# A change to a kernel

A Trainium2 kernel in raw Bass. Each change is traced through the code before it is run; then its result is given, and at the end why.

## The inputs

From the reference program:

~~~python
kernel_name = 'mk_seq_postln_d1_jaxref_r4_2d740a'
_drawn_inputs = setup_inputs
def setup_inputs(seed: int=0):
    np.random.seed(seed)
    _w = jnp.asarray
    def _L0_attn_setup():
        import jax, jax.numpy as jnp
        import numpy as np
        B, T, C = (2, 512, 512)
        NH, NKV, HD = (16, 8, 64)
        SOFTCAP = 50.0
        ROPE_BASE = 10000.0
        def _rotate_half(x):
            x1, x2 = (x[..., :x.shape[-1] // 2], x[..., x.shape[-1] // 2:])
            return jnp.concatenate((-x2, x1), axis=-1)
        def _rope_cos_sin(t, head_dim, dtype):
            inv_freq = 1.0 / ROPE_BASE ** (jnp.arange(0, head_dim, 2, dtype=jnp.int32).astype(jnp.float32) / head_dim)
            pos = jnp.arange(t, dtype=jnp.float32)
            freqs = pos[:, None] * inv_freq[None, :]
            emb = jnp.concatenate((freqs, freqs), axis=-1)
            return (jnp.cos(emb).astype(dtype)[None, None], jnp.sin(emb).astype(dtype)[None, None])
        key = jax.random.key(seed)
        ks = jax.random.split(key, 5)
        s = 0.02
        return {'X': jax.random.normal(ks[0], (B, T, C), dtype=jnp.float32), 'Wq': jax.random.normal(ks[1], (C, NH * HD), dtype=jnp.float32) * s, 'Wk': jax.random.normal(ks[2], (C, NKV * HD), dtype=jnp.float32) * s, 'Wv': jax.random.normal(ks[3], (C, NKV * HD), dtype=jnp.float32) * s, 'Wo': jax.random.normal(ks[4], (NH * HD, C), dtype=jnp.float32) * s}
    _L0_attn_in = _L0_attn_setup()
    def _L0_ffn_setup():
        import jax, jax.numpy as jnp
        import numpy as np
        EPS = 1e-07
        def per_token_quant_int8(x, eps=EPS):
            absmax = jnp.max(jnp.abs(x), axis=-1, keepdims=True)
            scale = jnp.maximum(absmax, eps) / 127.0
            q = jnp.clip(jnp.round(x / scale), -128, 127).astype(jnp.int8)
            return (q, scale)
        key = jax.random.key(seed)
        k1, k2, k3, k4 = jax.random.split(key, 4)
        B, S, IN, OUT = (4, 1024, 512, 512)
        x = jax.random.normal(k1, (B, S, IN), dtype=jnp.float32)
        weight = jax.random.randint(k2, (OUT, IN), -127, 128, dtype=jnp.int32).astype(jnp.int8)
        w_scale = jax.random.uniform(k3, (OUT, 1), dtype=jnp.float32) * 0.01 + 0.0001
        bias = jax.random.normal(k4, (OUT,), dtype=jnp.float32)
        return {'x': x, 'weight': weight, 'w_scale': w_scale, 'bias': bias}
    _L0_ffn_in = _L0_ffn_setup()
    _d = {'L0_attn_X': _L0_attn_in['X'], 'L0_attn_Wq': _L0_attn_in['Wq'], 'L0_attn_Wk': _L0_attn_in['Wk'], 'L0_attn_Wv': _L0_attn_in['Wv'], 'L0_attn_Wo': _L0_attn_in['Wo'], 'L0_ffn_weight': _L0_ffn_in['weight'], 'L0_ffn_w_scale': _L0_ffn_in['w_scale'], 'L0_ffn_bias': _L0_ffn_in['bias']}
    _x0 = _d['L0_attn_X']
    _d['L0_attn_X'] = jax.random.normal(jax.random.fold_in(jax.random.key(seed), 1), (4, 1024, 512), dtype=_x0.dtype)
    del _x0
    return _d
def setup_inputs(seed=0):
    import zlib
    import numpy as np
    out = dict(_drawn_inputs(seed))
    spreads = {}
    factors = {'L0_attn_Wq': 8.0, 'L0_attn_Wk': 8.0}
    for name, (base, spread) in spreads.items():
        noise = np.random.default_rng([zlib.crc32(name.encode()), seed]).standard_normal(out[name].shape)
        drawn = base * np.exp(spread * noise) if base else spread * noise
        out[name] = jnp.asarray(drawn.astype(out[name].dtype))
    for name, factor in factors.items():
        out[name] = (out[name] * factor).astype(out[name].dtype)
    return out
~~~

## The kernel

This version passes the check below. Parts that the changes do not touch are left out, as marked.

~~~python
from contextlib import ExitStack
import numpy as np
import concourse.bass as bass
from concourse import mybir
ALU = mybir.AluOpType
ACT = mybir.ActivationFunctionType
F32 = mybir.dt.float32
F32R = mybir.dt.float32r
BF16 = mybir.dt.bfloat16
F16 = mybir.dt.float16
I8 = mybir.dt.int8
I32 = mybir.dt.int32
AX_X = mybir.AxisListType.X
P = 128
NH, NKV, HD = 16, 8, 64
# ... lines 16 to 34 left out
):
    B, T, C = X.shape
    NT = T // P
    KC = C // P
    REP = NH // NKV
    KO = NH * HD // P
    G = 4
    GQ = T // G
    HT = T // 2
    UB = 4
    U = UB * B
    XU = 4
    XW = T // XU
# ... lines 48 to 81 left out
    UW = 3 * 2 * KC * P
    w_scratch = nc.dram_tensor("w_scratch", [P, UB * UW], F32, kind="Internal").ap()
    wv_scratch = nc.dram_tensor("wv_scratch", [P, 2 * KC * C], F32, kind="Internal").ap()
    wo_scratch = nc.dram_tensor("wo_scratch", [P, 2 * KO * C], F32, kind="Internal").ap()
# ... lines 86 to 90 left out
    with ExitStack() as ctx:
# ... lines 92 to 95 left out
        def over(name, base, shape, dt, skip=0):
            return nc.alloc_sbuf_tensor_at(name, shape, dt, offset=place[base] + skip)
        def sem(name):
            return ctx.enter_context(nc.semaphore(name))
        KB = 1024
        xT = sb("xT", [P, 2, KC, T], F32R)
        x_raw = over("x_raw", "xT", [P, KC, T], F32, skip=4 * KC * T)
        v = sb("v", [P, NT, VW], F32R)
# ... lines 104 to 119 stand in the diff
        q16T = over("q16T", "prob_hi", [P, KC, P], BF16, skip=6 * C)
        f16 = over("f16", "prob_hi", [P, C], F16, skip=4 * (T + C))
        work = sb("work", [P, 2, 2, T])
        work_r = over("work_r", "work", [P, 2, 2, T], F32R)
        rows = over("rows", "work", [P, KO * P], F32R)
        y_raw = over("y_raw", "work", [P, YRING, KO, P], F32, skip=4 * KB)
        y_lo = over("y_lo", "work", [P, YRING, KO, P], F32R, skip=4 * KB)
# ... lines 127 to 135 stand in the diff
        sums = over("sums", "x_in", [P, 2, 512], F32)
        table_rows = over("table_rows", "x_in", [P, 2, NT, HD // 2], F32)
        ffn_raw = over("ffn_raw", "x_in", [P, KC, C // 4], I32, skip=2 * KB)
        ffn_wT = sb("ffn_wT", [P, KC, C], BF16)
        div = sb("div", [P, G, P // G])
        ident = over("ident", "div", [P, P], F32)
        inverse = sb("inverse", [P, 2, P // G], F32R)
        spread = sb("spread", [P, P], F32R)
        spread_f32 = over("spread_f32", "prob_hi", [P, P], F32)
# ... lines 145 to 158 left out
        blocks = probs[:, :, :].rearrange("p a (h c) -> p (a h) c", h=2)
# ... lines 160 to 163 left out
        SPREAD_BANK, PV_BANK, PROJ_BANK = 2, 4, 6
        scores = ps[:, 0:4, :].rearrange("p (a h) c -> p a (h c)", a=2)
# ... lines 166 to 172 stand in the diff
        ffn_raw_in = sem("ffn_raw_in")
# ... lines 174 to 186 stand in the diff
        tables_kept = sem("tables_kept")
        const_zero = sem("const_zero")
# ... lines 189 to 192 left out
        wk_loaded = sem("wk_loaded")
        wq_loaded = sem("wq_loaded")
# ... lines 195 to 206 left out
        projected = sem("projected")
# ... lines 208 to 228 left out
        spread_set = sem("spread_set")
# ... lines 230 to 266 left out
        def chunks_upto(m, x):
            return 3 * m + x + 1
# ... lines 269 to 290 left out
        def wait_put(eng, m, x):
            for i in range(2):
                if x == 0:
                    eng.wait_ge(k_put[m % 2][i], k_puts_upto(m))
                else:
                    eng.wait_ge(q_put[m % 2][x - 1][i], q_puts_upto(m))
# ... lines 297 to 321 left out
        def turns(u, *steps):
            return tuple(s + (2, 1, 1)[x] for x, s in enumerate(steps)) if u == UB - 1 else steps
# ... lines 324 to 327 left out
        def group_in(b, g):
            if g <= LAG:
                return None
            j, s = divmod(g - LAG - 1, NS)
# ... lines 332 to 346 stand in the diff
                eng.wait_ge(scored, unit_scored(m - 2))
            if m % UB == 1 and m > 1:
                eng.wait_ge(o_done, rows_upto(m // UB - 1, NT - 1))
            buf = qk[:, m % 2, :, :, :]
            parts = work_r[:, place_of(m, x), :, :].bitcast(F32)
            for i in range(2):
                if x == 0:
                    for half in range(2):
                        src = parts[64 * half + 32 * i:64 * half + 32 * (i + 1)].rearrange("p a t -> p (a t)")
                        eng.dma_start(buf[64 * half:64 * (half + 1), i, 2:4, :].rearrange("p a t -> p (a t)").bitcast(F32),
                                      src.unsqueeze(1).broadcast_to([32, 2, 2 * T])).then_inc(k_put[m % 2][i], 16)
                else:
                    cols = slice((x - 1) * HT, x * HT)
# ... lines 360 to 367 left out
        def _(sp):
# ... lines 369 to 387 left out
            def store_inverse(b, c):
                sp.wait_ge(inverse_lo, divs_upto(b, c))
                for part in range(2):
                    sp.dma_start(r_scratch[part, c].rearrange("(p n) -> p n", p=P),
                                 inverse[:, part, :].bitcast(F32)).then_inc(div_stored[c], 16)
            def load_rows(b, t):
# ... lines 394 to 396 left out
                for part in range(2):
                    r0 = rows_at(t) + REP * part
# ... lines 399 to 419 stand in the diff
                sp.dma_start(w_v[:, :, :, :].rearrange("p w k n -> p (w k n)")[:, cols].bitcast(F32),
                             wv_scratch[:, cols]).then_inc(wv_loaded, 16)
            def put_sums(b, j, c):
# ... lines 423 to 425 left out
                if b >= 1 and (j, c) == (0, 0):
                    for s in range(YRING):
                        sp.wait_ge(y_loaded[s], 2 * ring_upto(b - 1, NT - 1 - (NT - 1 - s) % YRING, YRING))
                    for d in div_loaded:
# ... lines 430 to 467 stand in the diff
                    m = UB * b + u + 1
                    for s in range(2 * NS):
# ... lines 470 to 487 stand in the diff
                            put(sp, *at)
                        if s == turns(u, 0, 0, 12)[2] and m < U:
                            sp.wait_ge(projected, chunks_upto(m, 2))
                            if u == 2 and b + 1 < B:
# ... lines 492 to 500 stand in the diff
                            load_x_turned(b + 1, 3)
                        if u == 2 and b + 1 < B and s == 15:
                            load_wq(m + 1)
                        if u == UB - 1 and s == 11:
                            sp.wait_ge(scored, scores_upto(b, u * 2 * NS + NS - 1))
                            sp.dma_start(wo[:, 0, :, :].rearrange("p k n -> p (k n)").bitcast(F32),
                                         wo_scratch[:, 0:KO * C]).then_inc(wo_hi_loaded, 16)
                        if u == UB - 1 and s == 15:
# ... lines 509 to 521 left out
                sp.dma_start(wo[:, 1, :, :].rearrange("p k n -> p (k n)").bitcast(F32),
                             wo_scratch[:, KO * C:2 * KO * C]).then_inc(wo_lo_loaded, 16)
# ... lines 524 to 533 left out
                for t in range(NT):
# ... lines 535 to 542 left out
                    if t == 1 and b + 1 < B:
# ... lines 544 to 547 left out
                        load_wk(UB * b + UB + 1)
                        load_wq(UB * b + UB + 1)
        @block.tensor
        def _(pe):
            def project(m, x, lo, hi):
                b = m // UB
# ... lines 554 to 567 stand in the diff
                            pe.wait_ge(x1_done, rows_upto(b - 1, NT - 1))
                    elif x == 1:
                        pe.wait_ge(tables_kept, 2)
                products = [(n, k, w, a) for n in range(2) for k in range(KC) for w, a in ((0, 0), (0, 1), (1, 0))]
                for n, k, w, a in products[lo:hi]:
                    half, slot = (n, 0) if x == 0 else (x - 1, 1 + n)
                    mm = nc.tensor.matmul(ps[:, bank + n, :], w_ring[:, slot, w, k, :],
                                          xT[:, a, k, half * HT:(half + 1) * HT],
                                          start=(k == w == a == 0), stop=(k == KC - 1 and w == 1))
                if hi == len(products):
# ... lines 578 to 587 stand in the diff
                    if t == 2:
                        pe.wait_ge(capped, scores_upto(b - 1, NB - 2))
                if t >= (2 if b == 0 else 4):
# ... lines 591 to 596 stand in the diff
                                              start=(k == a == w == 0), stop=(k == KC - 1 and a == 1))
                mm.then_inc(v_summed, 1)
# ... lines 599 to 606 left out
            def score(b, g):
# ... lines 608 to 614 left out
                if g < 2 and b == 0:
                    pe.wait_ge(proj_read, chunks_upto(0, g))
# ... lines 617 to 630 left out
            def weigh(b, g):
# ... lines 632 to 636 left out
                for c, kt, col, q0, w in strips(s):
# ... lines 638 to 642 left out
                    if first and (j, c) < (0, 2) and b == 0:
                        pe.wait_ge(proj_read, chunks_upto(0, 2))
# ... lines 645 to 655 left out
            def spread_rows(b, t):
                if t == 0:
                    pe.wait_ge(spread_ready, 48)
                    if b + 1 == B:
                        pe.wait_ge(proj_read, chunks_upto(U - 1, 2))
# ... lines 661 to 671 left out
            def project_out(b, t, lo, hi):
# ... lines 673 to 676 left out
                if lo == 0:
# ... lines 678 to 684 left out
                    else:
                        pe.wait_ge(proj_read, chunks_upto(U - 1, 2))
# ... lines 687 to 693 left out
            def turn_q(b, t):
                pe.wait_ge(q_done, rows_upto(b, t))
                if t == 0:
                    pe.wait_ge(sums_kept, groups_upto(b, NKV - 1, G - 1))
                for k in range(KC):
                    mm = nc.tensor.transpose(q16_ps[:, k * P:(k + 1) * P], q16[:, k * P:(k + 1) * P], ident16[:, :])
                mm.then_inc(q_turned, 1)
            def linear(b, t):
# ... lines 702 to 704 left out
                if t >= 1:
                    pe.wait_ge(scaled, rows_upto(b, t - 1))
# ... lines 707 to 721 stand in the diff
                    for s in range(2 * NS):
                        g = u * 2 * NS + s
                        if not at_end(b, u, s):
                            score(b, g)
                        for part in range(3):
                            at = chunk_at(b, u, s - part, turns(u, 0, 5, 9))
                            if at and not (b >= 1 and u == 0 and at[1] == 0):
                                project(*at, 8 * part, 8 * part + 8)
# ... lines 730 to 767 left out
                if more:
                    project(m, 0, 8, 16)
                turn_q(b, NT - 1)
                if more:
                    project(m, 0, 16, 24)
                linear(b, NT - 1)
        @block.scalar
        def _(act):
            def split_x(b, u):
# ... lines 777 to 797 stand in the diff
                act.wait_ge(v_summed, rows_upto(b, t))
                if b >= 1 and t == 0:
                    act.wait_ge(pv_done, scores_upto(b - 1, NB - 1))
                nc.scalar.activation(v_high(t), ps[:, v_bank(b, t), :].rearrange("p (j d) -> p j d", j=NKV),
                                     ACT.Copy).then_inc(v_hi_done, 1)
            def keep_tables():
                for n, (table, bank) in enumerate(((cosT, PV_BANK), (sinT, 2))):
                    act.wait_ge(tables_turned, n + 1)
                    nc.scalar.activation(table[:, :], ps[:, bank:bank + 2, :].rearrange("p a c -> p (a c)"),
                                         ACT.Copy).then_inc(tables_kept, 1)
            def round_rope(m, x):
                act.wait_ge(rotated, chunks_upto(m, x))
                place = place_of(m, x)
                nc.scalar.activation(work_r[:, place, 1, :], work[:, place, 0, :], ACT.Copy).then_inc(rope_hi, 1)
# ... lines 812 to 828 left out
            def keep_sums(b, j, c):
# ... lines 830 to 839 left out
                nc.scalar.activation(sums[0:VJ, slot, :], ps[0:VJ, PV_BANK + c % 2, :], ACT.Copy).then_inc(sums_kept, 1)
            def round_y(b, t):
# ... lines 842 to 846 left out
                nc.scalar.activation(y_hi[t % 2][:, :, :], y_raw[:, y_place(t), :, :], ACT.Copy).then_inc(y_hi_done, 1)
# ... lines 848 to 869 left out
                act.dma_start(out_rows[b, t], ffn_tile(t)).then_inc(out_stored[t % FRING], 16)
            def keep_q(b, t):
# ... lines 872 to 899 stand in the diff
                    for s in range(2 * NS):
                        g = u * 2 * NS + s
                        if at := group_in(b, g):
                            keep_sums(b, *at)
                        if at := chunk_at(b, u, s, turns(u, 5, 10, 14)):
                            round_rope(*at)
                        if at_end(b, u, s) or at_end(b, u, s - 1):
                            continue
                        cap(b, g)
# ... lines 909 to 916 stand in the diff
                    for t in range(4):
                        round_v(b + 1, t)
                round_y(b, 0)
                if not more:
                    keep_sums(b, NKV - 1, G - 1)
                if more:
                    round_v(b + 1, 4)
                    round_v(b + 1, 5)
# ... lines 925 to 963 left out
        def _(dve):
            def split_x(b, u):
                dve.wait_ge(xT_hi, parts_upto(b, u))
                cols = slice(u * XW, (u + 1) * XW)
                nc.vector.tensor_tensor(xT[:, 1, :, cols], x_raw[:, :, cols],
                                        xT[:, 0, :, cols].bitcast(F32), ALU.subtract).then_inc(xT_lo, 1)
            def split_v(b, t):
                dve.wait_ge(v_hi_done, rows_upto(b, t))
# ... lines 972 to 991 stand in the diff
                    dve.wait_ge(tables_kept, 2)
                    dve.wait_ge(tables_turned, 2)
                if 3 * m + x >= 2:
                    wait_put(dve, *divmod(3 * m + x - 2, 3))
                if m % UB == 1 and m > 1:
                    dve.wait_ge(o_done, rows_upto(m // UB - 1, NT - 1))
                bank = chunk_bank(m, x)
                turned, crossed = (work[:, place_of(m, x), n, :].rearrange("p (a c) -> p a c", a=2) for n in range(2))
                halves = ps[:, bank:bank + 2, :]
                if x == 0:
                    cos_k, sin_k = (table[:, :].rearrange("p (a c) -> p a c", a=2) for table in (cosT, sinT))
                    nc.vector.tensor_tensor(turned, halves, cos_k, ALU.mult)
                    nc.vector.scalar_tensor_tensor(out=crossed[0:HD], in0=halves[HD:P], scalar=-1.0, in1=sin_k[0:HD],
                                                   op0=ALU.mult, op1=ALU.mult)
                    nc.vector.tensor_tensor(crossed[HD:P], halves[0:HD], sin_k[HD:P], ALU.mult).then_inc(proj_read, 1)
                    dve.wait_ge(proj_read, chunks_upto(m, x))
                    nc.vector.tensor_tensor(turned, turned, crossed, ALU.add).then_inc(rotated, 1)
                else:
                    cols = slice((x - 1) * HT, x * HT)
                    swapped = bass.AP(tensor=halves.tensor, offset=halves.offset + 512,
                                      ap=[[8 * 512, P], [-512, 2], [1, 512]])
                    cos_q, sin_q = (table[:, cols].unsqueeze(1).broadcast_to([P, 2, HT]) for table in (cosT, sinT))
                    nc.vector.tensor_tensor(turned, halves, cos_q, ALU.mult)
                    nc.vector.tensor_tensor(crossed, swapped, sin_q, ALU.mult).then_inc(proj_read, 1)
                    dve.wait_ge(proj_read, chunks_upto(m, x))
                    nc.vector.tensor_tensor(turned[:, 0, :], turned[:, 0, :], crossed[:, 0, :], ALU.subtract)
                    nc.vector.tensor_tensor(turned[:, 1, :], turned[:, 1, :], crossed[:, 1, :],
                                            ALU.add).then_inc(rotated, 1)
            def rope_low(m, x):
                dve.wait_ge(rope_hi, chunks_upto(m, x))
                place = place_of(m, x)
                nc.vector.tensor_tensor(work_r[:, place, 0, :], work[:, place, 0, :],
                                        work_r[:, place, 1, :].bitcast(F32), ALU.subtract).then_inc(rope_lo, 1)
            def round_probs(b, g):
# ... lines 1026 to 1033 left out
                nc.vector.tensor_copy(prob_hi[:, hi_place(g), :], probs[:, prob_place(g), :]).then_inc(rounded, 1)
            def low_probs(b, g):
                dve.wait_ge(rounded, scores_upto(b, g))
                nc.vector.tensor_tensor(prob_lo[:, prob_place(g), :], probs[:, prob_place(g), :],
                                        prob_hi[:, hi_place(g), :].bitcast(F32), ALU.subtract).then_inc(low_done, 1)
# ... lines 1039 to 1041 left out
            def invert(b, c):
# ... lines 1043 to 1050 left out
                nc.vector.tensor_tensor(inverse[:, 1, :], div[:, c, :], inverse[:, 0, :].bitcast(F32),
                                        ALU.subtract).then_inc(inverse_lo, 1)
# ... lines 1053 to 1107 left out
            nc.vector.tensor_copy(spread[0:REP, :], spread_f32[0:REP, :]).then_inc(spread_set, 1)
            dve.wait_ge(const_made, 3)
            nc.vector.tensor_copy(v[:, :, 0:V_LO].rearrange("p t (j e) -> p t j e", e=VJ)[:, :, :, ONE:VJ],
# ... lines 1111 to 1139 stand in the diff
                for u in range(UB):
                    for s in range(2 * NS):
                        g = u * 2 * NS + s
                        if at := chunk_at(b, u, s, turns(u, 3, 8, 12)):
                            rope_read(*at)
                        if (b, u, s) == (B - 1, UB - 1, 16):
# ... lines 1146 to 1196 left out
                if more:
# ... lines 1198 to 1203 stand in the diff
                nc.gpsimd.tensor_tensor(wo[:, 1, rows, :], wo_raw[:, rows, :], wo[:, 0, rows, :].bitcast(F32),
                                        ALU.subtract).then_inc(wo_lo_done, 1)
            def mask(b, g):
# ... lines 1207 to 1210 left out
                for col, n, step in diagonals(g % NS):
                    view = probs[:, prob_place(g), col:col + P]
# ... lines 1213 to 1217 left out
            def split_y(b, t):
                pool.wait_ge(y_hi_done, rows_upto(b, t))
                nc.gpsimd.tensor_tensor(y_lo[:, y_place(t), :, :], y_raw[:, y_place(t), :, :],
                                        y_hi[t % 2][:, :, :].bitcast(F32), ALU.subtract).then_inc(y_lo_done, 1)
# ... lines 1222 to 1247 left out
            for i in (ident, ident16):
                nc.gpsimd.affine_select(out=i[:, :], in_=i[:, :], compare_op=ALU.not_equal, fill=1.0, base=0,
                                        pattern=[[-1, P]], channel_multiplier=1).then_inc(const_made, 1)
            nc.gpsimd.affine_select(out=spread_f32[0:REP, :], in_=spread_f32[0:REP, :], compare_op=ALU.is_ge, fill=0.0,
                                    base=0, pattern=[[1, P]], channel_multiplier=-HD).then_inc(spread_made, 1)
# ... lines 1253 to 1287 stand in the diff
                    inverse_std(b, t - 1, 0, mv1, veps1, rstd1, z_done)
                    if t >= 3:
# ... lines 1290 to 1312 left out
def kernel(**inputs):
# ... lines 1314 to 1318 left out
    X = arrays.pop("L0_attn_X")
    arrays = {"X": X, "X_T": np.ascontiguousarray(X.transpose(0, 2, 1)), **arrays}
    B, T, C = X.shape
# ... lines 1322 to 1328 left out
~~~

## The check

Each version is built for the chip and then run in the instruction-level simulator with its race detector on. The run must end, and the outputs must be finite and agree with the reference within bounds. A version can fail by a data race, a semaphore race, a deadlock, NaN or inf, wrong values, a read of memory that it has not written, or a refusal by the build. The simulator fills memory that was never written with NaN and refuses most reads of bytes that still belong to an earlier tile.

## Change 1, to the kernel above

~~~diff
--- before.py
+++ after.py
@@ -104,16 +104,18 @@
         qk = sb("qk", [P, 2, 2, 4, T], F32R)
         wo = over("wo", "qk", [P, 2, KO, C], F32R, skip=32 * KB)
         wo_raw = over("wo_raw", "qk", [P, KO, C], F32, skip=48 * KB)
-        raw_q = over("raw_q", "qk", [P, KC, NH * HD], F32, skip=32 * KB)
-        raw_k = over("raw_k", "qk", [P, KC, NKV * HD], F32, skip=48 * KB)
-        raw_v = over("raw_v", "qk", [P, KC, NKV * HD], F32, skip=56 * KB)
+        raw_k0 = over("raw_k0", "qk", [P, KC, P], F32)
+        raw_q0 = over("raw_q0", "qk", [P, KC, 2 * P], F32, skip=4 * KB)
         w_ring = sb("w_ring", [P, 4, 2, KC, P], F32R)
+        raw_k1 = over("raw_k1", "w_ring", [P, KC, P], F32, skip=12 * KB)
+        raw_q1 = over("raw_q1", "w_ring", [P, KC, 2 * P], F32, skip=12 * KB)
         w_v = over("w_v", "w_ring", [P, 2, KC, C], F32R)
         w_scale = over("w_scale", "w_ring", [P, C], F32, skip=12 * KB)
         bias = over("bias", "w_ring", [P, C], F32, skip=14 * KB)
         probs = sb("probs", [P, PRING, T])
         prob_lo = over("prob_lo", "probs", [P, PRING, T], F32R)
         w_v0 = over("w_v0", "probs", [P, 2, KC, C], F32R)
+        raw_v = over("raw_v", "probs", [P, KC, C], F32, skip=8 * KB)
         prob_hi = sb("prob_hi", [P, HRING, T], F32R)
         z = over("z", "prob_hi", [P, 2, T], F32)[:, :, 0:C]
         q16 = over("q16", "prob_hi", [P, C], BF16, skip=4 * C)
@@ -127,9 +129,6 @@
         y_hi = [over("y_hi0", "probs", [P, KO, P], F32R, skip=12 * KB),
                 over("y_hi1", "prob_hi", [P, KO, P], F32R, skip=8 * KB)]
         tables = over("tables", "work", [P, 2, NT, 4, HD // 2], F32)
-        stages = [w_ring[:, 0:3, :, :, :]] + [
-            over(f"w_stage{n}", base, [P, 3, 2, KC, P], F32R, skip=skip)[:, :, :, :, :]
-            for n, base, skip in ((1, "qk", 0), (2, "qk", 12 * KB), (3, "prob_hi", 0))]
         cosT = sb("cosT", [P, T])
         sinT = sb("sinT", [P, T])
         x_in = sb("x_in", [P, XRING, C])
@@ -166,7 +165,7 @@
         q16_ps = ps[:, PV_BANK, 0:C // 2].bitcast(BF16)
         ffn_ps = ps[:, PV_BANK + 1, :]
         xT_loaded = [sem(f"xT_loaded{u}") for u in range(XU)]
-        wv_raw_in = sem("wv_raw_in")
+        wv_raw_in = [sem(f"wv_raw_in{n}") for n in range(2)]
         wk_raw_in = sem("wk_raw_in")
         wq_raw_in = sem("wq_raw_in")
         tables_in = sem("tables_in")
@@ -174,13 +173,15 @@
         wo_raw_in = sem("wo_raw_in")
         wv_hi_done = sem("wv_hi_done")
         wv_lo_done = sem("wv_lo_done")
-        w_hi_done = sem("w_hi_done")
-        w_lo_done = sem("w_lo_done")
-        w_lo_rest = sem("w_lo_rest")
+        wk_hi_done = sem("wk_hi_done")
+        wk_lo_done = sem("wk_lo_done")
+        wk_kept = sem("wk_kept")
+        wq_hi_done = sem("wq_hi_done")
+        wq_lo_done = sem("wq_lo_done")
+        wq_kept = sem("wq_kept")
         wo_hi_done = sem("wo_hi_done")
         wo_lo_done = sem("wo_lo_done")
         wv_stored = sem("wv_stored")
-        w_stored = [sem(f"w_stored{u}") for u in range(UB)]
         wo_stored = sem("wo_stored")
         tables_spread = sem("tables_spread")
         tables_turned = sem("tables_turned")
@@ -332,15 +333,21 @@
             return (j, LAST_TILE.index(s)) if s in LAST_TILE else None
         def v_high(t):
             return v[:, t, 0:V_LO].rearrange("p (j e) -> p j e", e=VJ)[:, :, 0:HD]
-        def raw_q_half(u, x):
-            return raw_q[:, :, :].rearrange("p k (h x d) -> p k h x d", x=2, d=HD // 2)[:, :, 4 * u:4 * u + 4, x, :]
-        def raw_k_half(u, x):
-            return raw_k[:, :, :].rearrange("p k (h x d) -> p k h x d", x=2, d=HD // 2)[:, :, 2 * u:2 * u + 2, x, :]
+        def raw_q_half(m, x):
+            raw = raw_q1 if m else raw_q0
+            return raw[:, :, :].rearrange("p k (h x d) -> p k h x d", x=2, d=HD // 2)[:, :, :, x, :]
+        def raw_k_half(m, x):
+            raw = raw_k1 if m else raw_k0
+            return raw[:, :, :].rearrange("p k (h x d) -> p k h x d", x=2, d=HD // 2)[:, :, :, x, :]
+        def k_half(w, x):
+            return w_ring[:, 0, w, :, x * HD:(x + 1) * HD].rearrange("p k (h d) -> p k h d", h=2)
+        def q_half(w, x):
+            return w_ring[:, 1 + x, w, :, :].rearrange("p k (h d) -> p k h d", h=4)
         def put(eng, m, x):
             eng.wait_ge(rope_lo, chunks_upto(m, x))
             if m == 0:
-                eng.wait_ge(w_stored[1], 16)
-                eng.wait_ge(w_stored[2], 16)
+                eng.wait_ge(wk_lo_done, 1)
+                eng.wait_ge(wq_lo_done, 1)
             if m == 1:
                 eng.wait_ge(wo_stored, 32)
             if m >= 2:
@@ -399,21 +406,45 @@
                     sp.dma_start(rows[r0:r0 + REP, :].rearrange("h (k n) -> h k n", k=KO).bitcast(F32),
                                  r_scratch[part, t // 2].rearrange("(k h t n) -> t h k n", k=KO, h=REP, t=2)[t % 2]
                                  ).then_inc(rows_loaded[t % 2], 16)
+            def ask_wk(m):
+                if m >= 1:
+                    sp.wait_ge(wk_hi_done, m)
+                if m >= 2:
+                    sp.wait_ge(wq_lo_done, m)
+                sp.dma_start((raw_k1 if m else raw_k0)[:, :, :],
+                             Wk.rearrange("(k p) n -> p k n", p=P)[:, :, m * P:(m + 1) * P]).then_inc(wk_raw_in, 16)
+            def ask_wq(m):
+                if m >= 1:
+                    sp.wait_ge(wk_lo_done, m + 1)
+                    sp.wait_ge(wq_hi_done, m)
+                sp.dma_start((raw_q1 if m else raw_q0)[:, :, :],
+                             Wq.rearrange("(k p) n -> p k n", p=P)[:, :, 2 * m * P:2 * (m + 1) * P]
+                             ).then_inc(wq_raw_in, 16)
+            def keep_wk(m):
+                sp.wait_ge(wk_lo_done, m + 1)
+                sp.dma_start(w_scratch[:, m * UW:m * UW + UW // 3],
+                             w_ring[:, 0, :, :, :].rearrange("p w k n -> p (w k n)").bitcast(F32)).then_inc(wk_kept, 16)
+            def keep_wq(m):
+                sp.wait_ge(wq_lo_done, m + 1)
+                sp.dma_start(w_scratch[:, m * UW + UW // 3:(m + 1) * UW],
+                             w_ring[:, 1:3, :, :, :].rearrange("p x w k n -> p (x w k n)").bitcast(F32)
+                             ).then_inc(wq_kept, 16)
             def load_wk(m):
                 u = m % UB
-                if m == 1:
-                    sp.wait_ge(w_stored[0], 16)
-                if m < UB:
-                    sp.wait_ge(w_stored[u], 16)
+                if m < 2 * UB:
+                    sp.wait_ge(wk_kept, 16 * UB)
                 sp.dma_start(w_ring[:, 0, :, :, :].rearrange("p w k n -> p (w k n)").bitcast(F32),
                              w_scratch[:, u * UW:u * UW + UW // 3]).then_inc(wk_loaded, 16)
             def load_wq(m):
                 u = m % UB
+                if m < 2 * UB:
+                    sp.wait_ge(wq_kept, 16 * UB)
                 sp.dma_start(w_ring[:, 1:3, :, :, :].rearrange("p x w k n -> p (x w k n)").bitcast(F32),
                              w_scratch[:, u * UW + UW // 3:(u + 1) * UW]).then_inc(wq_loaded, 16)
             def load_wv(b, part):
                 if b == 1:
                     sp.wait_ge(wv_stored, 16)
+                    sp.wait_ge(wq_lo_done, UB)
                 else:
                     sp.wait_ge(x2_done, rows_upto(b - 2, NT - 1))
                 cols = slice(part * KC * C // 2, (part + 1) * KC * C // 2)
@@ -430,38 +461,39 @@
                         sp.wait_ge(d, 16 * b)
                 sp.dma_start(y_scratch[c, :, j, :], sums[0:VJ, slot, :]).then_inc(sums_put[slot], 16)
             load_x_turned(0, 0)
-            sp.dma_start(raw_v[:, :, :], Wv.rearrange("(k p) n -> p k n", p=P)).then_inc(wv_raw_in, 16)
+            for n in range(2):
+                ks = slice(n * KC // 2, (n + 1) * KC // 2)
+                sp.dma_start(raw_v[:, ks, :], Wv.rearrange("(k p) n -> p k n", p=P)[:, ks, :]).then_inc(wv_raw_in[n], 16)
             load_x_turned(0, 1)
+            ask_wk(0)
             for n, table in enumerate((rope_cos, rope_sin)):
                 sp.dma_start(table_rows[:, n, :, :], table.rearrange("(t p) c -> p t c", p=P)).then_inc(tables_in, 16)
             load_x_turned(0, 2)
             load_x_turned(0, 3)
-            sp.dma_start(raw_k[:, :, :], Wk.rearrange("(k p) n -> p k n", p=P)).then_inc(wk_raw_in, 16)
-            sp.dma_start(raw_q[:, :, :], Wq.rearrange("(k p) n -> p k n", p=P)).then_inc(wq_raw_in, 16)
+            ask_wq(0)
+            sp.dma_start(wo_raw[:, :, :], Wo.rearrange("(k p) n -> p k n", p=P)).then_inc(wo_raw_in, 16)
             sp.dma_start(ffn_raw[:, :, :], ffn_weight_T.rearrange("(k p) c -> p k c", p=P)).then_inc(ffn_raw_in, 16)
             sp.wait_ge(spread_set, 1)
             for r0 in (REP, 32, 32 + REP):
                 sp.dma_start(spread[r0:r0 + REP, :].bitcast(F32), spread[0:REP, :].bitcast(F32)).then_inc(spread_ready, 16)
-            sp.wait_ge(wv_hi_done, 1)
-            sp.wait_ge(wv_lo_done, 1)
+            sp.wait_ge(wv_hi_done, 2)
+            sp.wait_ge(wv_lo_done, 2)
             sp.dma_start(wv_scratch[:, :], w_v0[:, :, :, :].rearrange("p w k n -> p (w k n)").bitcast(F32)
                          ).then_inc(wv_stored, 16)
-            for u in range(UB):
-                sp.wait_ge(w_hi_done, u + 1)
-                if u < 2:
-                    sp.wait_ge(w_lo_done, u + 1)
-                else:
-                    sp.wait_ge(w_lo_rest, u - 1)
-                sp.dma_start(w_scratch[:, u * UW:(u + 1) * UW],
-                             stages[u].rearrange("p x w k n -> p (x w k n)").bitcast(F32)).then_inc(w_stored[u], 16)
+            ask_wk(1)
+            keep_wk(0)
+            keep_wq(0)
             put(sp, 0, 0)
-            sp.wait_ge(projected, chunks_upto(0, 0))
-            load_wk(1)
             put(sp, 0, 1)
-            sp.dma_start(wo_raw[:, :, :], Wo.rearrange("(k p) n -> p k n", p=P)).then_inc(wo_raw_in, 16)
-            sp.wait_ge(projected, chunks_upto(0, 2))
-            load_wq(1)
+            ask_wq(1)
             put(sp, 0, 2)
+            keep_wk(1)
+            sp.wait_ge(wo_hi_done, 4)
+            sp.dma_start(wo_scratch[:, 0:KO * C], wo[:, 0, :, :].rearrange("p k n -> p (k n)").bitcast(F32)
+                         ).then_inc(wo_stored, 16)
+            sp.wait_ge(wo_lo_done, 4)
+            sp.dma_start(wo_scratch[:, KO * C:2 * KO * C], wo[:, 1, :, :].rearrange("p k n -> p (k n)").bitcast(F32)
+                         ).then_inc(wo_stored, 16)
             for b in range(B):
                 last = min(UB * b + UB, U - 1)
                 for u in range(UB):
@@ -470,18 +502,20 @@
                         g = u * 2 * NS + s
                         if at := group_in(b, g):
                             put_sums(b, *at)
-                        if m == 1 and s == 5:
-                            sp.wait_ge(wo_hi_done, 4)
-                            sp.dma_start(wo_scratch[:, 0:KO * C],
-                                         wo[:, 0, :, :].rearrange("p k n -> p (k n)").bitcast(F32)
-                                         ).then_inc(wo_stored, 16)
-                            sp.wait_ge(wo_lo_done, 4)
-                            sp.dma_start(wo_scratch[:, KO * C:2 * KO * C],
-                                         wo[:, 1, :, :].rearrange("p k n -> p (k n)").bitcast(F32)
-                                         ).then_inc(wo_stored, 16)
-                        if s == 3 and m % UB and m + 1 < U:
+                        if b == 0 and s == 4 and u < UB - 1:
+                            keep_wq(m)
+                        if b == 0 and s == 5 and u < UB - 2:
+                            ask_wk(m + 1)
+                        if b == 0 and s == 10 and u < UB - 2:
+                            keep_wk(m + 1)
+                            ask_wq(m + 1)
+                        if s == 3 and m % UB and UB <= m + 1 < U:
                             sp.wait_ge(projected, chunks_upto(m, 0))
                             load_wk(m + 1)
+                        if u == UB - 1 and s == 6 and m < U:
+                            sp.wait_ge(projected, chunks_upto(m, 0))
+                            load_wv(b + 1, 0)
+                            load_wv(b + 1, 3)
                         if u == UB - 1 and s == 14:
                             load_div(b, 0)
                         if at := chunk_at(b, u, s, turns(u, 6, 11, 15)):
@@ -492,9 +526,9 @@
                                 load_x_turned(b + 1, 0)
                                 load_x_turned(b + 1, 1)
                             elif m % UB == 0:
-                                for part in range(4):
-                                    load_wv(b + 1, part)
-                            elif m + 1 < U:
+                                load_wv(b + 1, 1)
+                                load_wv(b + 1, 2)
+                            elif UB <= m + 1 < U:
                                 load_wq(m + 1)
                         if u == 2 and b + 1 < B and s == 13:
                             load_x_turned(b + 1, 2)
@@ -554,14 +588,17 @@
                 bank = chunk_bank(m, x)
                 if lo == 0:
                     pe.wait_ge(xT_lo, parts_upto(b, XU - 1))
-                    if m == 0:
-                        pe.wait_ge(w_lo_done, 1)
-                    elif x == 0:
+                    if x == 0:
                         if m == 1:
                             pe.wait_ge(v_lo_done, rows_upto(0, NT - 1))
-                        pe.wait_ge(wk_loaded, 16 * m)
+                        if m < UB:
+                            pe.wait_ge(wk_lo_done, m + 1)
+                        else:
+                            pe.wait_ge(wk_loaded, 16 * (m - UB + 1))
+                    elif m < UB:
+                        pe.wait_ge(wq_lo_done, m + 1)
                     else:
-                        pe.wait_ge(wq_loaded, 16 * m)
+                        pe.wait_ge(wq_loaded, 16 * (m - UB + 1))
                     if m > 0:
                         pe.wait_ge(proj_read, chunks_upto(m, x) - 1)
                         if m % UB == 1 and m > 1:
@@ -578,10 +615,7 @@
                     mm.then_inc(projected, 1)
             def project_v(b, t):
                 pe.wait_ge(xT_lo, parts_upto(b, t * P // XW))
-                if b == 0:
-                    if t == 0:
-                        pe.wait_ge(wv_lo_done, 1)
-                else:
+                if b >= 1:
                     if t == 0:
                         pe.wait_ge(wv_loaded, 64 * b)
                         pe.wait_ge(proj_read, chunks_upto(UB * b, 2))
@@ -591,6 +625,8 @@
                     pe.wait_ge(v_lo_done, rows_upto(b, t - 2))
                 weights = w_v0 if b == 0 else w_v
                 for k in range(KC):
+                    if (b, t) == (0, 0) and k % 2 == 0:
+                        pe.wait_ge(wv_lo_done, k // 2 + 1)
                     for a, w in ((0, 0), (0, 1), (1, 0)):
                         mm = nc.tensor.matmul(ps[:, v_bank(b, t), :], xT[:, a, k, t * P:(t + 1) * P],
                                               weights[:, w, k, :],
@@ -707,15 +743,16 @@
                 for k in range(KC):
                     mm = nc.tensor.matmul(ffn_ps, q16T[:, k, :], ffn_wT[:, k, :], start=(k == 0), stop=(k == KC - 1))
                 mm.then_inc(acc_done, 1)
-            for t in range(5):
+            for t in range(4):
                 project_v(0, t)
-                if t == 1:
+                if t == 2:
                     turn_tables()
             project(0, 0, 0, 24)
             project(0, 1, 0, 24)
+            project_v(0, 4)
+            project(0, 2, 0, 24)
             for t in range(5, NT):
                 project_v(0, t)
-            project(0, 2, 0, 24)
             for b in range(B):
                 more = b + 1 < B
                 for u in range(UB):
@@ -777,21 +814,23 @@
                 act.wait_ge(xT_loaded[u], b * 16 + 16)
                 cols = slice(u * XW, (u + 1) * XW)
                 nc.scalar.activation(xT[:, 0, :, cols], x_raw[:, :, cols], ACT.Copy).then_inc(xT_hi, 1)
-            def split_w(u):
-                act.wait_ge(wk_raw_in, 16)
-                act.wait_ge(wq_raw_in, 16)
-                for x in range(2):
-                    nc.scalar.activation(stages[u][:, 0, 0, :, x * HD:(x + 1) * HD].rearrange("p k (h d) -> p k h d", h=2),
-                                         raw_k_half(u, x), ACT.Copy)
-                for x in range(2):
-                    cp = nc.scalar.activation(stages[u][:, 1 + x, 0, :, :].rearrange("p k (h d) -> p k h d", h=4),
-                                              raw_q_half(u, x), ACT.Copy)
-                cp.then_inc(w_hi_done, 1)
+            def split_wk(m):
+                act.wait_ge(wk_raw_in, 16 * (m + 1))
+                if m:
+                    act.wait_ge(projected, chunks_upto(m - 1, 0))
+                    act.wait_ge(wk_kept, 16 * m)
+                nc.scalar.activation(k_half(0, 0), raw_k_half(m, 0), ACT.Copy)
+                nc.scalar.activation(k_half(0, 1), raw_k_half(m, 1), ACT.Copy).then_inc(wk_hi_done, 1)
+            def split_wq(m):
+                act.wait_ge(wq_raw_in, 16 * (m + 1))
+                if m:
+                    act.wait_ge(projected, chunks_upto(m - 1, 2))
+                    act.wait_ge(wq_kept, 16 * m)
+                nc.scalar.activation(q_half(0, 0), raw_q_half(m, 0), ACT.Copy)
+                nc.scalar.activation(q_half(0, 1), raw_q_half(m, 1), ACT.Copy).then_inc(wq_hi_done, 1)
             def split_wo(n):
                 if n == 0:
                     act.wait_ge(wo_raw_in, 16)
-                    act.wait_ge(w_lo_done, 2)
-                    act.wait_ge(w_lo_rest, UB - 2)
                 rows = slice(2 * n, 2 * n + 2)
                 nc.scalar.activation(wo[:, 0, rows, :], wo_raw[:, rows, :], ACT.Copy).then_inc(wo_hi_done, 1)
             def round_v(b, t):
@@ -872,28 +911,32 @@
                 act.wait_ge(q_turned, rows_upto(b, t))
                 nc.scalar.activation(q16T[:, :, :].rearrange("p k n -> p (k n)"), q16_ps, ACT.Copy).then_inc(qT_ready, 1)
             split_x(0, 0)
-            act.wait_ge(wv_raw_in, 16)
-            nc.scalar.activation(w_v0[:, 0, :, :], raw_v[:, :, :], ACT.Copy).then_inc(wv_hi_done, 1)
+            for n in range(2):
+                act.wait_ge(wv_raw_in[n], 16)
+                ks = slice(n * KC // 2, (n + 1) * KC // 2)
+                nc.scalar.activation(w_v0[:, 0, ks, :], raw_v[:, ks, :], ACT.Copy).then_inc(wv_hi_done, 1)
             split_x(0, 1)
+            split_wk(0)
             split_x(0, 2)
             round_v(0, 0)
             split_x(0, 3)
             round_v(0, 1)
+            split_wq(0)
+            round_v(0, 2)
             keep_tables()
-            split_w(0)
-            round_v(0, 2)
             round_v(0, 3)
-            split_w(1)
+            split_wo(0)
+            split_wo(1)
+            round_rope(0, 0)
             round_v(0, 4)
-            split_w(2)
-            act.wait_ge(spread_set, 1)
-            split_w(3)
-            round_rope(0, 0)
+            round_rope(0, 1)
+            split_wk(1)
+            split_wo(2)
+            split_wo(3)
             round_v(0, 5)
-            round_rope(0, 1)
+            round_rope(0, 2)
             round_v(0, 6)
             round_v(0, 7)
-            round_rope(0, 2)
             for b in range(B):
                 more = b + 1 < B
                 for u in range(UB):
@@ -909,8 +952,10 @@
                         if more and (part := part_at(u, s)) is not None:
                             split_x(b + 1, part)
                         exponent(b, g)
-                        if b == 0 and u == 0 and s < 4:
-                            split_wo(s)
+                        if b == 0 and s == 1 and u < UB - 1:
+                            split_wq(u + 1)
+                        if b == 0 and s == 8 and u < UB - 2:
+                            split_wk(u + 2)
                 keep_sums(b, NKV - 1, G - 2)
                 if more:
                     keep_sums(b, NKV - 1, G - 1)
@@ -972,20 +1017,6 @@
                 nc.vector.tensor_tensor(v[:, t, V_LO:VW].rearrange("p (j d) -> p j d", j=NKV),
                                         ps[:, v_bank(b, t), :].rearrange("p (j d) -> p j d", j=NKV),
                                         v_high(t).bitcast(F32), ALU.subtract).then_inc(v_lo_done, 1)
-            def split_w(u):
-                dve.wait_ge(w_hi_done, u + 1)
-                for x in range(2):
-                    cols = slice(x * HD, (x + 1) * HD)
-                    nc.vector.tensor_tensor(stages[u][:, 0, 1, :, cols].rearrange("p k (h d) -> p k h d", h=2),
-                                            raw_k_half(u, x),
-                                            stages[u][:, 0, 0, :, cols].rearrange("p k (h d) -> p k h d", h=2)
-                                            .bitcast(F32), ALU.subtract)
-                for x in range(2):
-                    sub = nc.vector.tensor_tensor(stages[u][:, 1 + x, 1, :, :].rearrange("p k (h d) -> p k h d", h=4),
-                                                  raw_q_half(u, x),
-                                                  stages[u][:, 1 + x, 0, :, :].rearrange("p k (h d) -> p k h d", h=4)
-                                                  .bitcast(F32), ALU.subtract)
-                sub.then_inc(w_lo_done, 1)
             def rope_read(m, x):
                 dve.wait_ge(projected, chunks_upto(m, x))
                 if m == 0:
@@ -1111,29 +1142,27 @@
                                   one[:, :].unsqueeze(1).unsqueeze(1).broadcast_to([P, NT, NKV, 1])
                                   ).then_inc(ones_set, 1)
             split_x(0, 0)
-            dve.wait_ge(wv_hi_done, 1)
-            nc.vector.tensor_tensor(w_v0[:, 1, :, :], raw_v[:, :, :], w_v0[:, 0, :, :].bitcast(F32),
-                                    ALU.subtract).then_inc(wv_lo_done, 1)
+            for n in range(2):
+                dve.wait_ge(wv_hi_done, n + 1)
+                ks = slice(n * KC // 2, (n + 1) * KC // 2)
+                nc.vector.tensor_tensor(w_v0[:, 1, ks, :], raw_v[:, ks, :], w_v0[:, 0, ks, :].bitcast(F32),
+                                        ALU.subtract).then_inc(wv_lo_done, 1)
             split_x(0, 1)
             split_x(0, 2)
             split_v(0, 0)
             split_x(0, 3)
-            split_v(0, 1)
-            split_v(0, 2)
-            split_w(0)
-            split_v(0, 3)
-            split_w(1)
-            split_v(0, 4)
+            for t in range(1, 4):
+                split_v(0, t)
             rope_read(0, 0)
             rope_low(0, 0)
             rope_read(0, 1)
+            split_v(0, 4)
+            rope_low(0, 1)
+            rope_read(0, 2)
             split_v(0, 5)
-            rope_low(0, 1)
+            rope_low(0, 2)
             split_v(0, 6)
             split_v(0, 7)
-            rope_read(0, 2)
-            rope_low(0, 2)
-            dve.wait_ge(w_stored[UB - 1], 16)
             dve.wait_ge(wv_stored, 16)
             for b in range(B):
                 more = b + 1 < B
@@ -1198,6 +1227,16 @@
                     low_probs(b + 1, 1)
         @block.gpsimd
         def _(pool):
+            def split_wk(m):
+                pool.wait_ge(wk_hi_done, m + 1)
+                nc.gpsimd.tensor_tensor(k_half(1, 0), raw_k_half(m, 0), k_half(0, 0).bitcast(F32), ALU.subtract)
+                nc.gpsimd.tensor_tensor(k_half(1, 1), raw_k_half(m, 1), k_half(0, 1).bitcast(F32), ALU.subtract
+                                        ).then_inc(wk_lo_done, 1)
+            def split_wq(m):
+                pool.wait_ge(wq_hi_done, m + 1)
+                nc.gpsimd.tensor_tensor(q_half(1, 0), raw_q_half(m, 0), q_half(0, 0).bitcast(F32), ALU.subtract)
+                nc.gpsimd.tensor_tensor(q_half(1, 1), raw_q_half(m, 1), q_half(0, 1).bitcast(F32), ALU.subtract
+                                        ).then_inc(wq_lo_done, 1)
             def split_wo(n):
                 pool.wait_ge(wo_hi_done, n + 1)
                 rows = slice(2 * n, 2 * n + 2)
@@ -1253,35 +1292,30 @@
             pool.wait_ge(spread_made, 1)
             nc.gpsimd.affine_select(out=spread_f32[0:REP, :], in_=spread_f32[0:REP, :], compare_op=ALU.is_ge, fill=0.0,
                                     base=HD - 1, pattern=[[-1, P]], channel_multiplier=HD).then_inc(spread_made, 1)
+            split_wk(0)
             pool.wait_ge(tables_in, 32)
             nc.gpsimd.tensor_copy(tables[:, :, :, :, :].rearrange("p n t r d -> p (n t) r d"),
                                   table_rows[:, :, :, :].rearrange("p n t d -> p (n t) d").unsqueeze(2)
                                   .broadcast_to([P, 2 * NT, 4, HD // 2])).then_inc(tables_spread, 1)
-            for u in range(2, UB):
-                pool.wait_ge(w_hi_done, u + 1)
-                for x in range(2):
-                    cols = slice(x * HD, (x + 1) * HD)
-                    nc.gpsimd.tensor_tensor(stages[u][:, 0, 1, :, cols].rearrange("p k (h d) -> p k h d", h=2),
-                                            raw_k_half(u, x),
-                                            stages[u][:, 0, 0, :, cols].rearrange("p k (h d) -> p k h d", h=2)
-                                            .bitcast(F32), ALU.subtract)
-                for x in range(2):
-                    sub = nc.gpsimd.tensor_tensor(stages[u][:, 1 + x, 1, :, :].rearrange("p k (h d) -> p k h d", h=4),
-                                                  raw_q_half(u, x),
-                                                  stages[u][:, 1 + x, 0, :, :].rearrange("p k (h d) -> p k h d", h=4)
-                                                  .bitcast(F32), ALU.subtract)
-                sub.then_inc(w_lo_rest, 1)
+            split_wq(0)
             pool.wait_ge(ffn_raw_in, 16)
             nc.gpsimd.tensor_copy(ffn_wT[:, :, :].rearrange("p k c -> p (k c)"),
                                   ffn_raw[:, :, :].rearrange("p k c -> p (k c)").bitcast(I8)).then_inc(ffn_cast, 1)
+            split_wo(0)
+            split_wo(1)
+            split_wk(1)
+            split_wo(2)
+            split_wo(3)
             for b in range(B):
                 for u in range(UB):
                     for s in range(2 * NS):
                         g = u * 2 * NS + s
                         if not at_end(b, u, s):
                             mask(b, g)
-                        if b == 0 and u == 0 and 1 <= s < 5:
-                            split_wo(s - 1)
+                        if b == 0 and s == 1 and u < UB - 1:
+                            split_wq(u + 1)
+                        if b == 0 and s == 8 and u < UB - 2:
+                            split_wk(u + 2)
                 split_y(b, 0)
                 split_y(b, 1)
                 for t in range(1, NT):
~~~

### Trace

**Step 1. Hunks in order.**
- Buffers: `raw_q`, `raw_k` and `raw_v` leave `qk`. `raw_k0` and `raw_q0` sit in `qk`, `raw_k1` and `raw_q1` in slot 3 of `w_ring`, `raw_v` in `probs` at 8 KiB. `stages` goes.
- Semaphores: `wv_raw_in` becomes two. `w_hi_done`, `w_lo_done`, `w_lo_rest` and `w_stored` are replaced by `wk_*` and `wq_*`.
- Helpers: `raw_*_half`, `k_half`, `q_half`. `put` for m=0 has new waits.
- SP: `ask_*` and `keep_*` are added, `load_*` gets new waits, Wv comes in halves, the prologue is reordered, loop triggers are new, and `load_wv` is split 0,3 then 1,2.
- PE: waits of `project` and `project_v`, and the prologue order.
- ACT, DVE, Pool: weight splits are per unit, ACT high and Pool low; `split_wo` moves to the prologue.

**Step 2. Places in bytes.** `qk` is 2·2·4·1024·4 = 64 KiB. `raw_k0` takes 0–2 KiB and `raw_q0` 4–8 KiB. `wo[:,0]` takes 32–48 and `wo_raw` 48–64, so they do not meet. `w_ring` is 16 KiB; slots 0–2 end at 12 KiB, and both `raw_k1` (2 KiB) and `raw_q1` (4 KiB) lie in slot 3, over each other. `raw_v` is 4·512·4 = 8 KiB at 8–16 KiB, exactly `w_v0[:,1]`. `y_hi0` already reaches 16 KiB of `probs`. No allocation grows.

**Step 3. Is the in-place Wv split safe?** ACT writes `w_v0[:,0,ks]` at 0–8 KiB from `raw_v[:,ks]`. DVE waits `wv_hi_done` n+1 and writes `w_v0[:,1,ks]` with the same addressing as its input `raw_v[:,ks]`, element onto itself. ACT's read is finished by that wait. PE waits `wv_lo_done` k//2+1 at k=0 and k=2, and the halves are k 0–1 and 2–3. The store waits for 2 and 2.

**Step 4. Shapes.** `raw_q*` has 256 columns = 4·2·32, against `q_half` 128 = 4·32. `raw_k*` has 128 = 2·2·32, against `k_half` 64 = 2·32. Columns m·128 and 2m·128 match the old head slices 2u and 4u. `UW` = 3072; K keeps 1024 elements and Q 2048. GpSimd operands are all in SBUF.

**Step 5. Are the raws overwritten early?** `put(0,*)` covers 0–32 KiB and waits `wk_lo_done` 1 and `wq_lo_done` 1; each low follows its high, so both readers are done. `put(1,*)` covers 32–64 KiB and waits `wo_stored` 32, the total of both stores. In slot 3, `ask_wq(1)` waits `wk_lo_done` 2 (`raw_k1` free); `ask_wk(2)` waits `wk_hi_done` 2 and `wq_lo_done` 2 (`raw_q1` free); `ask_wq(2)` waits `wk_lo_done` 3. The last, m=3, follows the same pattern, and `load_wv(1,3)` waits `wq_lo_done` 4.

**Step 6. Do the ring slots turn over in order?** `split_wk(m)` waits `projected` of (m-1,0) and `wk_kept` 16m; `split_wq(m)` waits (m-1,2) and `wq_kept` 16m. The Pool write follows the high semaphore. Could increments of two DMAs mix? `keep_wk(m)` needs `wk_lo_done` m+1, which follows ACT's wait on 16m, so only one is in flight. `ask_wk(m)` needs `wk_hi_done` m, after the wait on 16m; `ask_wq` likewise. The Trainium skill warns of two DMAs in flight sharing one semaphore; these chains prevent it.

**Step 7. Prologue run by hand.**
- PE: v0, v1, v2, tables, v3, (0,0), (0,1), v4, (0,2), v5–v7.
- ACT has rounded v0 and v1 and split Q0 before v2, then keeps tables. Pool does `split_wk(0)` and the tables copy before `split_wq(0)`; neither needs PE.
- Could v4 stall? It needs `v_lo_done` 3; DVE does v1–v3 before `rope_read(0,0)`. ACT reaches `round_v(0,4)` after `round_rope(0,0)`, which needs only (0,0).
- DVE `rope_read(0,1)` precedes `split_v(0,4)`; (0,1) precedes v4 on PE. ACT `round_rope(0,1)` follows.
- `rope_read(0,2)` waits for put (0,0). SP passes `ask_wk(1)`, `keep_wk(0)`, `keep_wq(0)`, all satisfied by unit 0, then puts it.
- ACT `split_wk(1)` needs `wk_kept` 16 and raw 32, both issued before that put. SP `ask_wq(1)` then gets `wk_lo_done` 2 from Pool after `split_wo(0)` and `split_wo(1)`.
- v5 needs `v_lo_done` 4, v6 needs 5, v7 needs 6; DVE supplies 6 after `rope_read(0,2)`. No circle.

**Step 8. PSUM in the prologue.** The waits in `score` and `weigh` place chunks (0,0), (0,1), (0,2) in banks 0, 2 and 4, the last two over the table banks. `pe.wait_ge(tables_kept, 2)` at (0,1) covers both. `v_bank` is left out; its two-deep wait and m=1's wait on `v_lo_done` 8 remain.

**Step 9. Loop, b=0.** u=0: ACT and Pool split Q1 at s=1; PE needs it at s=5. SP keeps Q1 at 4, asks K2 at 5; ACT and Pool split K2 at 8, needing projected (1,0) from s=0–2; SP keeps K2 and asks Q2 at 10. u=1 does Q2 and K3, asking Q3. u=2 splits Q3 and keeps it at s=4. K kept: 0,1,2,3 = 64; Q kept: 0,1,2,3 = 64. At u=2, s=3, `load_wk(4)` asks for 64 and gets it; `load_wq(4)` comes at s=15. PE waits 16·(4-4+1) = 16, one load. Unit 5 then waits 32.

**Step 10. `load_wv` split.** At u=3 the K chunk of m=4 is projected at s=2–4; SP waits for it at s=6 and fills slots 0 and 3. Slots 1 and 2 wait for `projected(m,2)`. Total 64 per batch. For b+1≥2 the old wait on `x2_done` still guards `w_scale` and `bias` in slot 3. No printed line loads them between s=6 and s=14; some SP lines are left out.

**Step 11. Removed waits.** ACT's `spread_set` and DVE's `w_stored[3]` guarded stage 3 in `prob_hi`, now gone; DVE itself reads `spread_f32` before rounding, and its waits on its own `proj_read` between the two cover that read. ACT's wait on `w_lo_done` and `w_lo_rest` before `split_wo` guarded `raw_q` and `raw_k` under `wo`, now elsewhere. The first `probs` write against the `wv_scratch` store: DVE keeps `wv_stored`; ACT's waits in `cap` and `exponent` are left out. `w_v0` occupied `probs` before as well, and `put` never waited for that store.

**Step 12. Weighing.** No fault stands on printed lines. The riskiest new access is the shared slot 3 of `w_ring`, closed by `sp.wait_ge(wq_lo_done, m)` in `ask_wk` and `sp.wait_ge(wk_lo_done, m + 1)` in `ask_wq`. What remains open is unprinted: ACT's guard on `probs`, and slot 3 loads of `w_scale`. The forecast is a pass.

Verdict before the run: it passes the check (chance of passing: 82 in 100).

### Result

The version passed the check. It also gave the right result on a Trainium2 chip.

## Why change 1 passed

A near version failed with a semaphore race:

~~~text
SemaphoreRace: SP (I-100) increments semaphore 106:wk_raw_in from 16 to 32 and is not ordered after Activation (I-8452)'s wait for it >= 16, which can be met by SP (I-85) (incremented it to 16) and also by this update: on hardware the wait may pass after either.
~~~

From that version to this one:

~~~diff
--- before.py
+++ after.py
@@ -408,4 +408,6 @@
                                  ).then_inc(rows_loaded[t % 2], 16)
             def ask_wk(m):
+                if m >= 1:
+                    sp.wait_ge(wk_hi_done, m)
                 if m >= 2:
                     sp.wait_ge(wq_lo_done, m)
@@ -415,4 +417,5 @@
                 if m >= 1:
                     sp.wait_ge(wk_lo_done, m + 1)
+                    sp.wait_ge(wq_hi_done, m)
                 sp.dma_start((raw_q1 if m else raw_q0)[:, :, :],
                              Wq.rearrange("(k p) n -> p k n", p=P)[:, :, 2 * m * P:2 * (m + 1) * P]
~~~

The easiest break is the reuse of one semaphore for successive weight loads. `split_wk(0)` on ACT waits for `wk_raw_in` 16, and SP later issues `ask_wk(1)`, which raises it to 32. In this version `sp.wait_ge(wk_hi_done, m)` with m=1 stands before that DMA. `wk_hi_done` reaches 1 only after ACT has passed its wait for 16 and copied the first K slice.

The near version lacks that line, and the message names exactly this pair: SP's update from 16 to 32 against Activation's wait for >= 16. SP's earlier waits on `wv_hi_done` and `wv_lo_done` cannot order it, because ACT issues its V copies before `split_wk(0)`. `keep_wk(0)`, whose `wk_lo_done` wait would order it, comes after `ask_wk(1)`.

From the code, later loads have other cover: `ask_wk(2)` waits `wq_lo_done` 2, and ACT runs `split_wk(1)` before `split_wq(1)`. So m=1 is where the added line is indispensable.

The deciding rule stands behind the message: an increment that could also meet a wait must be ordered after it, or after the increments that the wait counted. The Trainium skill's DMA page gives the chip-side reason: with two DMAs in flight on one semaphore, the later one's early engine completions can fill the earlier one's count. The near version on a chip: not run.

The trace in hindsight. The forecast was right. Step 6 decided it: it ties `ask_wk(m)` to `wk_hi_done` m "after the wait on 16m", which is the line the near version lacked. Step 12 named the shared slot 3 of `w_ring` as the riskiest access; its closing lines hold, but the near run points to the semaphore order that step 6 had closed. The doubts of steps 8, 10 and 11 rested on left-out lines: `v_bank`, the loads of `w_scale` and `bias`, and ACT's guard on `probs`. The simulator pass settles them for the checker; the chip run shows only a right result.

To carry over. When one bulk load is cut into successive DMAs on one cumulative semaphore, check that each later DMA is issued only after something that follows the consumer's wait for the earlier count or the increments which that wait counted, starting with the second DMA, even when its destination is different memory.
